# Softmax attention, token-shift mixing, linear attention and gated MLP with residuals

A Trainium2 kernel in Tile, and a series of changes to it. Each change is traced through the code, then its result is given.

The kernel first runs softmax attention tick by tick: `pass1` finds row maxima on PE and VectorE, and `pass2` recomputes the scores, adds the negated maxima by matmul and takes the exponential on ScalarE. The normalised result plus the input is stored in the DRAM tiles `mids`. A second phase streams 512-row blocks through four generators, stage_f, stage_a, stage_b and stage_i, at lags 0, LAG_A, LAG_B and LAG_I periods, and the strings RAMP and FULL give the order in which their parts are traced. `InOrder` keeps PE, ScalarE and VectorE in program order, while GpSimd and the DMAs may be reordered. Slots of the tile pools and dependencies derived from tile accesses order everything else.

## The inputs

The reference program's inputs, by name, type and shape:

~~~text
L0_attn_inputs: float32 [4, 2048, 256]
L0_attn_rotation_params: float32 [16, 16]
L0_attn_entangle_params: float32 [16, 16]
L0_ffn_W_r: float32 [256, 256]
L0_ffn_W_k: float32 [256, 256]
L0_ffn_W_v: float32 [256, 256]
L0_ffn_mu_r: float32 [256]
L0_ffn_mu_k: float32 [256]
L1_attn_wq: float32 [256, 256]
L1_attn_wk: float32 [256, 256]
L1_attn_wv: float32 [256, 256]
L1_attn_w1: float32 [1024, 256]
L1_attn_b1: float32 [1024]
L1_attn_w2: float32 [256, 1024]
L1_attn_b2: float32 [256]
L1_attn_g1: float32 [256]
L1_attn_be1: float32 [256]
L1_attn_g2: float32 [256]
L1_attn_be2: float32 [256]
L1_ffn_w_gate: int32 [768, 256]
L1_ffn_w_up: int32 [768, 256]
L1_ffn_w_down: int32 [256, 768]
~~~

## The kernel

This version passes the check below.

~~~python
from contextlib import ExitStack
import numpy as np
import concourse.bass as bass
import concourse.tile as tile
from concourse import mybir
from concourse._compat import with_exitstack
from concourse.masks import make_identity
FP = mybir.dt.float32
FR = mybir.dt.float32r
I32 = mybir.dt.int32
AF = mybir.ActivationFunctionType
ALU = mybir.AluOpType
AX = mybir.AxisListType
PSUM = bass.MemoryType.PSUM
P = 128
C = 256
CC = C // P
EPS_LN = 1e-5
EPS_ATTN = 1e-6
DEQUANT = float(np.float32(1.0 / 127.0))
HD = 16
GH = 4
HROWS = 64
VW = HD + 1
IB = 512
LEAD = 20
VLAG = 2
class InOrder:
    def __init__(self, tc, engine):
        self._tc, self._engine = tc, engine
    def __getattr__(self, name):
        method = getattr(self._engine, name)
        return lambda *args, **kw: self._tc.keep_in_program_order(method(*args, **kw))
@with_exitstack
def sandwich_kernel(ctx: ExitStack, tc: tile.TileContext, a: dict, out: bass.AP):
    nc = tc.nc
    B, T, _ = a["x"].shape
    NIT = T // P
    NBLK = T // IB
    NTILE = B * NIT
    NG = C // (HD * GH)
    FF = a["w1T"].shape[1]
    HID = a["wgT"].shape[1]
    NF = FF // P
    NHID = HID // P
    const = ctx.enter_context(tc.tile_pool(name="const", bufs=1))
    dram = ctx.enter_context(tc.tile_pool(name="dram", bufs=1, space=bass.MemoryType.DRAM))
    x_rows = a["x"].rearrange("b (t p) c -> p (b t) c", p=P)
    out_rows = out.rearrange("b (t p) c -> p (b t) c", p=P)
    mids = [
        [dram.tile([P, 4, C], FP, tag=f"mid{b}_{k}", name=f"mid{b}_{k}") for k in range(NBLK)]
        for b in range(B)
    ]
    ident = const.tile([P, P], FP, tag="ident", name="ident")
    make_identity(nc, ident)
    neghalf = const.tile([P, NIT], FP, tag="neghalf", name="neghalf")
    nc.gpsimd.memset(neghalf, -0.5)
    qk_scale = const.tile([P, NG], FP, tag="qk_scale", name="qk_scale")
    for i, src in enumerate((a["rot"], a["ent"])):
        nc.scalar.dma_start(
            out=qk_scale[64 * i : 64 * i + 64, :],
            in_=src.rearrange("(n h) d -> (h d) n", h=GH),
        )
    nc.vector.tensor_scalar(
        qk_scale[:64, :], qk_scale[:64, :], 1.0 / float(np.sqrt(HD)), None, ALU.mult
    )
    def vec(name, n):
        t = const.tile([P, n], FP, tag=name, name=name)
        nc.scalar.dma_start(out=t, in_=a[name].rearrange("(c p) -> p c", p=P))
        return t
    mu_r, mu_k = vec("mu_r", CC), vec("mu_k", CC)
    g1, be1, g2, be2 = (vec(n, CC) for n in ("g1", "be1", "g2", "be2"))
    b1 = vec("b1", NF)
    b2 = const.tile([P, C], FP, tag="b2", name="b2")
    nc.scalar.dma_start(out=b2, in_=a["b2"].partition_broadcast(P))
    om_r = const.tile([P, CC], FP, tag="om_r", name="om_r")
    om_k = const.tile([P, CC], FP, tag="om_k", name="om_k")
    for om, mu in ((om_r, mu_r), (om_k, mu_k)):
        nc.vector.tensor_scalar(om, mu, -1.0, 1.0, ALU.mult, ALU.add)
    def weight(pool, name, rows, cols):
        t = pool.tile([P, rows // P, cols], FP, tag=name, name=name)
        nc.scalar.dma_start(out=t, in_=a[name].rearrange("(c p) d -> p c d", p=P))
        return t
    WrT, WkT, WvT, wqT = (weight(const, n, C, C) for n in ("WrT", "WkT", "WvT", "wqT"))
    wkv = const.tile([P, CC, 2 * C], FP, tag="wkv", name="wkv")
    for i, n in enumerate(("wkT", "wvT")):
        nc.scalar.dma_start(
            out=wkv[:, :, i * C : (i + 1) * C], in_=a[n].rearrange("(c p) d -> p c d", p=P)
        )
    w1T = weight(const, "w1T", C, FF)
    w2T = weight(const, "w2T", FF, C)
    def ln_stats(pool, srcs, tag, dve=nc.vector):
        n = len(srcs)
        st = pool.tile([P, n, 6], FP, tag=f"{tag}_st", name=f"{tag}_st")
        mv = pool.tile([P, n, 2], FP, tag=f"{tag}_mv", name=f"{tag}_mv")
        ve = pool.tile([P, n], FP, tag=f"{tag}_ve", name=f"{tag}_ve")
        rs = pool.tile([P, n], FP, tag=f"{tag}_rs", name=f"{tag}_rs")
        for i, s in enumerate(srcs):
            dve.bn_stats(st[:, i, :], s)
            dve.bn_aggr(mv[:, i, :], st[:, i, :])
        dve.tensor_scalar(ve, mv[:, :, 1], EPS_LN, None, ALU.add)
        nc.gpsimd.tensor_tensor(rs, ve, neghalf[:, :n], ALU.pow)
        return mv, rs
    def ln_apply(dst, src, mv, rs, i, dve=nc.vector):
        dve.tensor_scalar(
            dst, src, mv[:, i, 0:1], rs[:, i : i + 1], ALU.subtract, ALU.mult
        )
    with ExitStack() as s:
        att = s.enter_context(tc.tile_pool(name="att", bufs=1))
        att2 = s.enter_context(tc.tile_pool(name="att2", bufs=2))
        ppool = s.enter_context(tc.tile_pool(name="probs", bufs=3))
        ps_1 = s.enter_context(tc.tile_pool(name="ps_1", bufs=3, space=PSUM))
        ps_2 = s.enter_context(tc.tile_pool(name="ps_2", bufs=2, space=PSUM))
        ps_a = s.enter_context(tc.tile_pool(name="ps_a", bufs=1, space=PSUM))
        pe, act, dve = (InOrder(tc, e) for e in (nc.tensor, nc.scalar, nc.vector))
        NGB = B * NG
        STEPS = NIT * NBLK
        xs, xps, qs, ks, xms, picks = {}, [], [], [], [], []
        for r in range(2):
            xp = att.tile([P, NIT, GH * VW + 32 - VW], FP, tag=f"xp{r}", name=f"xp{r}")
            nc.gpsimd.memset(xp, 1.0)
            xps.append(xp)
            qs.append([att.tile([P, T], FR, tag=f"q{r}{p}", name=f"q{r}{p}") for p in range(2)])
            ks.append([att.tile([P, T], FR, tag=f"k{r}{p}", name=f"k{r}{p}") for p in range(2)])
            xm = att.tile([P, 4, P], FR, tag=f"xm{r}", name=f"xm{r}")
            nc.gpsimd.memset(xm.bitcast(FP), 0.0)
            xms.append(xm)
        for p in range(2):
            pick = att.tile([P, P], FR, tag=f"pick{p}", name=f"pick{p}")
            nc.gpsimd.memset(pick.bitcast(FP), 0.0)
            for i in range(2):
                r0 = 64 * i + 32 * p
                nc.gpsimd.memset(pick.bitcast(FP)[r0 : r0 + 2, :], 1.0)
            picks.append(pick)
        stats, maxima, mrows, outs, accs, probs, scores = {}, {}, {}, {}, {}, {}, {}
        def heads(n):
            return xps[n % 2][:, :, : GH * VW].rearrange("p t (h d) -> p t h d", d=VW)
        def load(b):
            xs[b] = att2.tile([P, NIT, C], FP, tag="x", name="x")
            for k in range(NBLK):
                nc.sync.dma_start(
                    out=xs[b][:, 4 * k : 4 * k + 4, :],
                    in_=x_rows[:, b * NIT + 4 * k : b * NIT + 4 * k + 4, :],
                )
        def prep_stats(b, it):
            if it == 0:
                stats[b] = [
                    att2.tile([P, NIT] + more, FP, tag=f"lnx_{t}", name=f"lnx_{t}")
                    for t, more in (("nm", []), ("rs", []), ("mv", [2]), ("st", [6]))
                ]
            nm, rs, mv, st = stats[b]
            dve.bn_stats(st[:, it, :], xs[b][:, it, :])
            dve.bn_aggr(mv[:, it, :], st[:, it, :])
            if it % 4 == 3:
                t = slice(it - 3, it + 1)
                dve.tensor_scalar(nm[:, t], mv[:, t, 0], -1.0, None, ALU.mult)
                nc.gpsimd.tensor_scalar(rs[:, t], mv[:, t, 1], EPS_LN, None, ALU.add)
                nc.gpsimd.tensor_tensor(rs[:, t], rs[:, t], neghalf[:, :4], ALU.pow)
        def prep_x(n, blk):
            b, g = divmod(n, NG)
            nm, rs = stats[b][:2]
            for i in range(4 * blk, 4 * blk + 4):
                nc.gpsimd.tensor_scalar(
                    heads(n)[:, i, :, :HD],
                    xs[b][:, i, g * GH * HD : (g + 1) * GH * HD].rearrange(
                        "p (h d) -> p h d", d=HD
                    ),
                    nm[:, i : i + 1],
                    rs[:, i : i + 1],
                    ALU.add,
                    ALU.mult,
                )
        def prep_xd(n, blk):
            b, g = divmod(n, NG)
            nm, rs = stats[b][:2]
            xd = att.tile([P, 4, 2, GH * HD], FP, tag="xd", name="xd")
            for i in range(4):
                it = 4 * blk + i
                xh = xs[b][:, it, g * GH * HD : (g + 1) * GH * HD]
                nc.gpsimd.tensor_scalar(
                    xd[:, i],
                    xh.unsqueeze(1).broadcast_to([P, 2, GH * HD]),
                    nm[:, it : it + 1],
                    rs[:, it : it + 1],
                    ALU.add,
                    ALU.mult,
                )
            return xd
        def split(n, blk, tick):
            pending[tick] = n, blk, prep_xd(n, blk)
        def prep_qk(n, blk, xd, t):
            for i in range(4):
                pe.transpose(t[:, i, :], xd[:, i].rearrange("p a c -> p (a c)"), ident)
            return lambda: parts_qk(n, blk, t)
        def parts_qk(n, blk, t):
            t = t.rearrange("p i c -> p (i c)")
            scale = qk_scale[:, n % NG : n % NG + 1]
            hi = att2.tile([P, IB], FR, tag="hi", name="hi")
            lo = att2.tile([P, IB], FR, tag="lo", name="lo")
            xe = att.tile([P, IB], FP, tag="xe", name="xe")
            act.activation(hi, t, AF.Copy, scale=scale)
            act.activation(xe, t, AF.Copy, scale=scale)
            nc.gpsimd.tensor_tensor(lo, xe, hi.bitcast(FP), ALU.subtract)
            cols = slice(blk * IB, (blk + 1) * IB)
            for p in range(2):
                for r in range(4):
                    for dst, part, c0 in (
                        (qs[n % 2][p], (hi, lo, hi, lo)[r], 32 * p),
                        (ks[n % 2][p], (hi, hi, lo, lo)[r], 64 + 32 * p),
                    ):
                        nc.sync.dma_start(
                            out=dst.bitcast(FP)[r::4, cols], in_=part.bitcast(FP)[c0 : c0 + 32, :]
                        )
        def product(out, lhs, l0, rhs, r0, half, last):
            rows = slice(HROWS * half, HROWS * (half + 1))
            pe.matmul(
                out, lhsT=lhs[rows, l0 : l0 + P], rhs=rhs[rows, r0 : r0 + IB], start=True, stop=last
            )
        def pass1(st, h):
            n, i = divmod(st, STEPS)
            it, jq = divmod(i, NBLK)
            blk = it // 4
            if it % 4 == 0 and (n, blk) not in maxima:
                maxima[n, blk] = att2.tile([P, 4, GH, NBLK], FP, tag="mx", name="mx")
            t = ps_1.tile([P, IB], FP, tag="s", name="s")
            pair, half = divmod(h, 2)
            product(t, qs[n % 2][pair], it * P, ks[n % 2][pair], jq * IB, half, True)
            dve.tensor_reduce(maxima[n, blk][:, it % 4, h, jq : jq + 1], t, AX.X, ALU.max)
        def pass2(st, h, part):
            n, i = divmod(st, STEPS)
            iq, jt = divmod(i, NIT)
            pair, half = divmod(h, 2)
            if part == 0:
                if half == 0:
                    scores[pair] = ps_2.tile([P, 2, IB], FP, tag="w", name="w")
                product(
                    scores[pair][:, half, :],
                    ks[n % 2][pair],
                    jt * P,
                    qs[n % 2][pair],
                    iq * IB,
                    half,
                    False,
                )
                return
            rows = slice(HROWS * half, HROWS * (half + 1))
            pe.matmul(
                scores[pair][:, half, :],
                lhsT=picks[pair][rows, :],
                rhs=mrows[n, iq][rows, :],
                start=False,
                stop=True,
            )
            if half == 1:
                p = ppool.tile([P, 2, IB], FP, tag=f"p{pair}", name=f"p{pair}")
                act.activation(p, scores.pop(pair), AF.Exp)
                probs[st, pair] = p
        def max_parts(n, blk):
            xm = xms[blk % 2]
            nm = att2.tile([P, 4, 2, 2], FP, tag="nm", name="nm")
            dve.tensor_reduce(
                nm.rearrange("p t a s -> p t (a s)"),
                maxima.pop((n, blk)),
                AX.X,
                ALU.max,
                negate=True,
            )
            parts = xm.rearrange("p t (s a k) -> p t a s k", s=2, a=4)[:, :, :2]
            dve.tensor_copy(parts[..., 0], nm)
            dve.tensor_tensor(
                parts[..., 1], nm, parts.bitcast(FP)[..., 0], ALU.subtract
            )
        def max_rows(n, blk, t):
            xm = xms[blk % 2]
            for i in range(4):
                pe.transpose(t[:, i, :], xm.bitcast(FP)[:, i, :], ident)
            m = att2.tile([P, IB], FR, tag="mrow", name="mrow")
            mrows[n, blk] = m
            return lambda: act.copy(m, t.rearrange("p i c -> p (i c)"))
        def values(st):
            n, i = divmod(st, STEPS)
            iq, jt = divmod(i, NIT)
            if jt == 0:
                accs[n, iq] = ps_a.tile([P, IB], FP, tag="acc", name="acc")
            acc = accs[n, iq]
            for h in range(GH):
                pe.matmul(
                    acc[32 * h : 32 * h + 32, :],
                    lhsT=xps[n % 2][:, jt, h * VW : h * VW + 32],
                    rhs=probs[st, h // 2][:, h % 2, :],
                    start=(jt == 0),
                    stop=(jt == NIT - 1),
                )
            for pair in range(2):
                probs.pop((st, pair))
        def evacuate(n, iq):
            o = att2.tile([P, IB], FP, tag="oT", name="oT")
            act.copy(o, accs.pop((n, iq)))
            return o
        def finish(n, iq, o):
            b, g = divmod(n, NG)
            t = ps_1.tile([P, 4, GH, 32], FP, tag="s", name="ot")
            for i in range(4):
                pe.transpose(
                    t[:, i, :, :].rearrange("p h d -> p (h d)"), o[:, i * P : (i + 1) * P], ident
                )
            rec = att2.tile([P, 4, GH], FP, tag="rec", name="rec")
            dve.reciprocal(rec, t[:, :, :, HD])
            if g == 0 and iq == 0:
                outs[b] = att.tile([P, NIT, C], FP, tag="attn", name="attn")
            dst = outs[b][:, 4 * iq : 4 * iq + 4, g * GH * HD : (g + 1) * GH * HD]
            dve.tensor_tensor(
                dst.rearrange("p i (h d) -> p i h d", d=HD),
                t[:, :, :, :HD],
                rec.unsqueeze(3).broadcast_to([P, 4, GH, HD]),
                ALU.mult,
            )
            if g == NG - 1:
                attn = outs[b][:, 4 * iq : 4 * iq + 4, :]
                st, mv, rs = (
                    att2.tile([P, 4] + more, FP, tag=f"lno_{t}", name=f"lno_{t}")
                    for t, more in (("st", [6]), ("mv", [2]), ("rs", []))
                )
                def sums(i):
                    dve.bn_stats(st[:, i, :], attn[:, i, :])
                    dve.bn_aggr(mv[:, i, :], st[:, i, :])
                def end():
                    nc.gpsimd.tensor_scalar(rs, mv[:, :, 1], EPS_LN, None, ALU.add)
                    nc.gpsimd.tensor_tensor(rs, rs, neghalf[:, :4], ALU.pow)
                    for i in range(4):
                        ln_apply(attn[:, i, :], attn[:, i, :], mv, rs, i, nc.gpsimd)
                    xb = xs[b][:, 4 * iq : 4 * iq + 4, :]
                    nc.gpsimd.tensor_tensor(xb, xb, attn, ALU.add)
                    nc.sync.dma_start(out=mids[b][iq], in_=xb)
                for i in range(4):
                    at(now[0] + 1 + i, lambda i=i: sums(i))
                at(now[0] + 4, end)
        later, now, pending, rows, done = {}, [0], {}, [], []
        def at(tick, fn):
            later.setdefault(tick, []).append(fn)
        load(0)
        load(1)
        for blk in range(NBLK):
            for i in range(4):
                prep_stats(0, 4 * blk + i)
            t = ps_2.tile([P, 2, 4, P], FP, tag="w", name="t")
            prep_qk(0, blk, prep_xd(0, blk), t[:, 1])()
        for blk in range(NBLK):
            prep_x(0, blk)
        for n in range(1, NGB):
            t0 = (n - 1) * STEPS + LEAD + VLAG + 4
            if n % NG == 0:
                if n > NG:
                    at(t0 - 3 * STEPS, lambda b=n // NG: load(b))
                for it in range(NIT):
                    at(t0 - 20 + it, lambda b=n // NG, it=it: prep_stats(b, it))
            for blk in range(NBLK):
                t = (n - 1) * STEPS + 25 + 8 * blk
                at(t - 3, lambda n=n, blk=blk, t=t: split(n, blk, t))
                at(t + 1, lambda n=n, blk=blk: prep_x(n, blk))
        order = (
            ((1, 3), (2, 0), (3, 0), (2, 1), (3, 1), (1, 0))
            + ((1, 1), (2, 2), (3, 2), (2, 3), (1, 2), (3, 3))
        )
        for tick in range(NGB * STEPS + LEAD + VLAG):
            now[0] = tick
            st1, st2 = tick, tick - LEAD
            if st2 >= VLAG:
                st = st2 - VLAG
                values(st)
                if st % NIT == NIT - 1:
                    n, iq = st // STEPS, st % STEPS // NIT
                    done.append((n, iq, evacuate(n, iq)))
            for kind, h in order:
                if kind == 1 and st1 < NGB * STEPS:
                    pass1(st1, h)
                if kind > 1 and 0 <= st2 < NGB * STEPS:
                    pass2(st2, h, kind - 2)
            if st1 < NGB * STEPS and st1 % 16 == 15:
                n, blk = st1 // STEPS, st1 % STEPS // 16
                max_parts(n, blk)
                rows.append((n, blk))
            turned = []
            if (tick % 16 == 1 and rows) or tick in pending:
                t = ps_2.tile([P, 2, 4, P], FP, tag="w", name="t")
                if tick % 16 == 1 and rows:
                    turned.append(max_rows(*rows.pop(), t[:, 0]))
                if tick in pending:
                    turned.append(prep_qk(*pending.pop(tick), t[:, 1]))
            if tick % 16 == 1 and done:
                finish(*done.pop())
            for fn in turned:
                fn()
            for fn in later.pop(tick, []):
                fn()
        finish(*done.pop())
        while later:
            now[0] = min(later)
            for fn in later.pop(now[0]):
                fn()
    pe, act, dve = (InOrder(tc, e) for e in (nc.tensor, nc.scalar, nc.vector))
    wpool = ctx.enter_context(tc.tile_pool(name="wpool", bufs=1))
    wq = {
        n: wpool.tile([P, rows // P, cols], FP, tag=n, name=n)
        for n, rows, cols in (("wgT", C, HID), ("wuT", C, HID), ("wdT", HID, C))
    }
    NB = B * NBLK
    LAG_A, LAG_B, LAG_I = 2, 2 + NBLK, 3 + NBLK
    blocks = ctx.enter_context(tc.tile_pool(name="blocks", bufs=LAG_I + 2))
    quer = ctx.enter_context(tc.tile_pool(name="quer", bufs=LAG_B - LAG_A + 1))
    small = ctx.enter_context(tc.tile_pool(name="small", bufs=LAG_B - LAG_A + 2))
    one = ctx.enter_context(tc.tile_pool(name="one", bufs=1))
    two = ctx.enter_context(tc.tile_pool(name="two", bufs=2))
    three = ctx.enter_context(tc.tile_pool(name="three", bufs=3))
    ps_t = ctx.enter_context(tc.tile_pool(name="ps_t", bufs=2, space=PSUM))
    ps_m = ctx.enter_context(tc.tile_pool(name="ps_m", bufs=4, space=PSUM))
    ps_kv = ctx.enter_context(tc.tile_pool(name="ps_kv", bufs=1, space=PSUM))
    def convert(name):
        wi = one.tile(list(wq[name].shape), I32, tag="gT", name="wi")
        nc.sync.dma_start(out=wi, in_=a[name].rearrange("(c p) d -> p c d", p=P))
        dve.tensor_scalar(wq[name], wi, DEQUANT, None, ALU.mult)
    kvms, vs = [], []
    for r in range(2):
        kvm = one.tile([P, CC, P + 4], FP, tag=f"kvm{r}", name=f"kvm{r}")
        nc.gpsimd.memset(kvm, 0.0)
        kvms.append(kvm)
        v = one.tile([P, CC, P + 4], FP, tag=f"v{r}", name=f"v{r}")
        nc.gpsimd.memset(v, 1.0 / T)
        vs.append(v)
    def mm_tile():
        return ps_m.tile([P, IB], FP, tag="m", name="m")
    def linear(dst, lhs, rhs, n):
        for c in range(n):
            pe.matmul(dst, lhsT=lhs(c), rhs=rhs(c), start=(c == 0), stop=(c == n - 1))
    def sums(src, tag, pool=two):
        return ln_stats(pool, [src[:, i, :] for i in range(4)], tag, dve)
    def apply(dst, src, stats):
        for i in range(4):
            ln_apply(dst[:, i, :], src[:, i, :], *stats, i, dve)
    def norm(dst, src, stats):
        mv, rs = stats
        nb = two.tile([P, 4], FP, tag="nb", name="nb")
        nc.gpsimd.tensor_tensor(nb, mv[:, :, 0], rs, ALU.mult)
        nc.gpsimd.tensor_scalar(nb, nb, -1.0, None, ALU.mult)
        for i in range(4):
            act.activation(
                dst[:, i, :],
                src[:, i, :],
                AF.Identity,
                bias=nb[:, i : i + 1],
                scale=rs[:, i : i + 1],
            )
    def to_channels(src, evac):
        for c in range(CC):
            t = ps_t.tile([P, 4, P], FP, tag="t", name="t")
            for i in range(4):
                pe.transpose(t[:, i, :], src[:, i, c * P : (c + 1) * P], ident)
            evac(c, t.rearrange("p i k -> p (i k)"))
    def block_tile(tag):
        return (three if tag == "h" else two).tile([P, 4, C], FP, tag=tag, name=tag)
    def residual(x, o):
        for i in range(4):
            nc.gpsimd.tensor_tensor(x[:, i, :], x[:, i, :], o[:, i, :], ALU.add)
    def elu1(dst, src, n):
        e = three.tile([P, IB], FP, tag="tmp", name="elu")
        dve.tensor_scalar(e[:, :n], src, 0.0, None, ALU.min)
        act.activation(e[:, :n], e[:, :n], AF.Exp)
        dve.scalar_tensor_tensor(dst, src, 0.0, e[:, :n], ALU.max, ALU.add)
    xs, before, queries, kvacc, tails = {}, {}, {}, {}, {}
    def load(j):
        xs[j] = blocks.tile([P, 4, C], FP, tag="x", name="x")
        nc.sync.dma_start(out=xs[j], in_=mids[j // NBLK][j % NBLK])
    def stage_f(j):
        x = xs[j]
        st = sums(x, "lnf")
        yield "sums"
        h = block_tile("h")
        norm(h, x, st)
        yield "norm"
        hT = one.tile([P, CC, IB + 1], FP, tag="hT", name="hT")
        if j % NBLK == 0:
            dve.memset(hT[:, :, 0:1], 0.0)
        else:
            dve.tensor_copy(hT[:, :, 0:1], tails[j - 1])
        to_channels(h, lambda c, t: act.copy(hT[:, c, 1 : IB + 1], t))
        tails[j] = two.tile([P, CC, 1], FP, tag="tail", name="tail")
        dve.tensor_copy(tails[j], hT[:, :, IB : IB + 1])
        yield "turn"
        mixed = []
        for mu, om, nm in ((mu_k, om_k, "xk"), (mu_r, om_r, "xr")):
            m = one.tile([P, CC, IB], FP, tag=nm, name=nm)
            for c in range(CC):
                w = three.tile([P, IB], FP, tag="tmp", name="shift")
                act.activation(w, hT[:, c, 0:IB], AF.Copy, scale=om[:, c : c + 1])
                dve.scalar_tensor_tensor(
                    m[:, c, :], hT[:, c, 1 : IB + 1], mu[:, c : c + 1], w, ALU.mult, ALU.add
                )
            mixed.append(m)
        xk, xr = mixed
        yield "mix"
        ka = one.tile([P, CC, IB], FP, tag="ka", name="ka")
        for d in range(CC):
            kp = mm_tile()
            linear(kp, lambda c: WkT[:, c, d * P : (d + 1) * P], lambda c: xk[:, c, :], CC)
            act.activation(ka[:, d, :], kp, AF.Relu)
            nc.gpsimd.tensor_tensor(ka[:, d, :], ka[:, d, :], ka[:, d, :], ALU.mult)
            yield f"k{d}"
        r = one.tile([P, 4, C], FP, tag="r", name="r")
        for i in range(4):
            rp = mm_tile()
            linear(
                rp[:, :C], lambda c: xr[:, c, i * P : (i + 1) * P], lambda c: WrT[:, c, :], CC
            )
            act.activation(r[:, i, :], rp[:, :C], AF.Sigmoid)
        yield "r"
        o = block_tile("o")
        for i in range(4):
            vp = mm_tile()
            linear(
                vp[:, :C], lambda c: ka[:, c, i * P : (i + 1) * P], lambda c: WvT[:, c, :], CC
            )
            dve.tensor_tensor(o[:, i, :], vp[:, :C], r[:, i, :], ALU.mult)
        yield "v"
        st = sums(o, "lno")
        yield "osums"
        apply(o, o, st)
        residual(x, o)
        yield "x"
    def affine(dst, g, be):
        return lambda c, t: act.activation(
            dst[:, c, :], t, AF.Identity, bias=be[:, c : c + 1], scale=g[:, c : c + 1]
        )
    def stage_a(j):
        x, k = xs[j], j % NBLK
        before[j] = st = sums(x, "lna", small)
        yield "sums"
        h = block_tile("h")
        norm(h, x, st)
        st = sums(h, "lnz")
        yield "norm"
        norm(h, h, st)
        yield "norm2"
        zT = three.tile([P, CC, IB], FP, tag="zT", name="zT")
        to_channels(h, affine(zT, g1, be1))
        yield "turn"
        queries[j] = QT = quer.tile([P, CC, IB], FP, tag="QT", name="QT")
        for d in range(CC):
            qp = mm_tile()
            linear(qp, lambda c: wqT[:, c, d * P : (d + 1) * P], lambda c: zT[:, c, :], CC)
            elu1(QT[:, d, :], qp, IB)
            yield f"q{d}"
        if k == 0:
            kvacc[0] = [ps_kv.tile([P, P + 4], FP, tag=f"kv{c}", name=f"kv{c}") for c in range(CC)]
        kv = kvacc[0]
        def gather(i, K, V):
            for c in range(CC):
                pe.matmul(
                    kv[c],
                    lhsT=K[:, c * P : (c + 1) * P],
                    rhs=V[:, c, :],
                    start=(k == 0 and i == 0),
                    stop=(k == NBLK - 1 and i == 3),
                )
        last = None
        for i in range(4):
            kvp = mm_tile()
            linear(kvp, lambda c: zT[:, c, i * P : (i + 1) * P], lambda c: wkv[:, c, :], CC)
            K = two.tile([P, C], FP, tag="K", name="K")
            elu1(K, kvp[:, :C], C)
            V = vs[i % 2]
            act.activation(
                V[:, :, :P],
                kvp[:, C:].rearrange("p (c d) -> p c d", c=CC),
                AF.Copy,
                scale=1.0 / T,
            )
            if last:
                gather(*last)
            last = i, K, V
            yield f"kv{i}"
        gather(*last)
        if k == NBLK - 1:
            kvm = kvms[j // NBLK % 2]
            for c in range(CC):
                for g in range(4):
                    rows = slice(32 * g, 32 * g + 32)
                    dve.tensor_copy(kvm[rows, c, rows], kv[c][rows, rows])
                    dve.tensor_copy(
                        kvm[rows, c, P + g : P + g + 1], kv[c][rows, P + g : P + g + 1]
                    )
        yield "kv4"
    def stage_b(j):
        x, kvm, QT = xs[j], kvms[j // NBLK % 2], queries.pop(j)
        mv, rs = before.pop(j)
        hb = one.tile([P, 4, C], FP, tag="hb", name="hb")
        for i in range(4):
            ln_apply(hb[:, i, :], x[:, i, :], mv, rs, i, nc.gpsimd)
        yield "pre"
        for i in range(4):
            mp = mm_tile()
            m3 = mp[:, : CC * (P + 4)].rearrange("p (c k) -> p c k", c=CC)
            for c in range(CC):
                pe.matmul(
                    m3[:, c, :],
                    lhsT=QT[:, c, i * P : (i + 1) * P],
                    rhs=kvm[:, c, :],
                    start=True,
                    stop=True,
                )
            zr = two.tile([P, CC, 4], FP, tag="zr", name="zr")
            dve.tensor_scalar(zr, m3[:, :, P : P + 4], EPS_ATTN / T, None, ALU.add)
            dve.reciprocal(zr, zr)
            msg = three.tile([P, C], FP, tag="msg", name="msg")
            dve.tensor_tensor(
                msg.rearrange("p (c h v) -> p c h v", c=CC, h=4),
                m3[:, :, :P].rearrange("p c (h v) -> p c h v", h=4),
                zr.unsqueeze(3).broadcast_to([P, CC, 4, 32]),
                ALU.mult,
            )
            nc.gpsimd.tensor_tensor(hb[:, i, :], hb[:, i, :], msg, ALU.add)
        yield "msg"
        st = sums(hb, "lnb")
        yield "sums"
        z = block_tile("h")
        norm(z, hb, st)
        yield "norm"
        zT = three.tile([P, CC, IB], FP, tag="zT", name="zT")
        to_channels(z, affine(zT, g2, be2))
        yield "turn"
        hf = one.tile([P, NF, IB], FP, tag="hf", name="hf")
        for f in range(NF):
            fp = mm_tile()
            linear(fp, lambda c: w1T[:, c, f * P : (f + 1) * P], lambda c: zT[:, c, :], CC)
            act.activation(hf[:, f, :], fp, AF.Gelu, bias=b1[:, f : f + 1])
            if f % 2:
                yield f"up{f // 2}"
        o = block_tile("o")
        for i in range(4):
            yp = mm_tile()
            linear(yp[:, :C], lambda f: hf[:, f, i * P : (i + 1) * P], lambda f: w2T[:, f, :], NF)
            dve.tensor_tensor(o[:, i, :], yp[:, :C], b2, ALU.add)
            nc.gpsimd.tensor_tensor(o[:, i, :], o[:, i, :], hb[:, i, :], ALU.add)
            yield f"down{i}"
        st = sums(o, "lno")
        yield "osums"
        apply(o, o, st)
        residual(x, o)
        yield "x"
    def stage_i(j):
        x = xs.pop(j)
        st = sums(x, "lni")
        yield "sums"
        h = block_tile("h")
        norm(h, x, st)
        yield "norm"
        hT = three.tile([P, CC, IB], FP, tag="zT", name="hT")
        to_channels(h, lambda c, t: dve.tensor_copy(hT[:, c, :], t))
        yield "turn"
        gT = one.tile([P, NHID, IB], FP, tag="gT", name="gT")
        for f in range(NHID):
            gp, up = mm_tile(), mm_tile()
            for w, dst in ((wq["wgT"], gp), (wq["wuT"], up)):
                linear(dst, lambda c: w[:, c, f * P : (f + 1) * P], lambda c: hT[:, c, :], CC)
            gs = three.tile([P, IB], FP, tag="tmp", name="gs")
            act.activation(gs, gp, AF.Silu)
            dve.tensor_tensor(gT[:, f, :], gs, up, ALU.mult)
            yield f"gate{f}"
        o = block_tile("o")
        for i in range(4):
            yp = mm_tile()
            linear(
                yp[:, :C],
                lambda f: gT[:, f, i * P : (i + 1) * P],
                lambda f: wq["wdT"][:, f, :],
                NHID,
            )
            act.copy(o[:, i, :], yp[:, :C])
            yield f"down{i}"
        st = sums(o, "lno")
        yield "osums"
        apply(o, o, st)
        residual(x, o)
        nc.sync.dma_start(out=out_rows[:, 4 * j : 4 * j + 4, :], in_=x)
        yield "x"
    FULL = (
        "f:turn i:turn b:msg i:gate0 a:turn last:i.osums f:mix i:gate1 b:sums last:i.x load i:gate2 f:k0 "
        "b:norm i:gate3 f:k1 f:r b:turn i:gate4 b:up0 i:gate5 f:v b:up1 f:osums b:up2 f:x b:up3 "
        "a:q0 next:f.sums b:down0 a:q1 next:a.sums b:down1 next:f.norm b:down2 next:a.norm b:down3 "
        "a:kv0 next:b.pre i:down0 b:osums a:kv1 i:down1 b:x a:kv2 next:a.norm2 i:down2 next:i.sums "
        "a:kv3 i:down3 a:kv4 next:i.norm"
    )
    RAMP = (
        "load f:turn a:turn f:mix a:q0 next:a.sums a:q1 f:k0 next:a.norm f:k1 a:kv0 next:f.sums a:kv1 "
        "next:a.norm2 a:kv2 next:f.norm a:kv3 f:r a:kv4 f:v f:osums f:x next:b.pre"
    )
    MAKE = {"f": (stage_f, 0), "a": (stage_a, LAG_A), "b": (stage_b, LAG_B), "i": (stage_i, LAG_I)}
    live = {}
    def step(p, stage, part):
        make, lag = MAKE[stage]
        j = p - lag
        if not 0 <= j < NB:
            return
        if (stage, j) not in live:
            live[stage, j] = make(j)
        name = next(live[stage, j])
        assert name == part, (stage, j, name, part)
    load(0)
    step(0, "f", "sums")
    step(0, "f", "norm")
    for p in range(NB + LAG_I + 1):
        if p < 3:
            convert(("wgT", "wuT", "wdT")[p])
        for item in (RAMP if p < LAG_B else FULL).split():
            if item == "load":
                if p + 1 < NB:
                    load(p + 1)
                continue
            stage, part = item.split(":")
            at = p
            if stage in ("next", "last"):
                at = p + 1 if stage == "next" else p - 1
                stage, part = part.split(".")
            step(at, stage, part)
_PLAIN = {
    "x": "L0_attn_inputs",
    "rot": "L0_attn_rotation_params",
    "ent": "L0_attn_entangle_params",
    "mu_r": "L0_ffn_mu_r",
    "mu_k": "L0_ffn_mu_k",
    "b1": "L1_attn_b1",
    "b2": "L1_attn_b2",
    "g1": "L1_attn_g1",
    "be1": "L1_attn_be1",
    "g2": "L1_attn_g2",
    "be2": "L1_attn_be2",
}
_TRANSPOSED = {
    "WrT": "L0_ffn_W_r",
    "WkT": "L0_ffn_W_k",
    "WvT": "L0_ffn_W_v",
    "wqT": "L1_attn_wq",
    "wkT": "L1_attn_wk",
    "wvT": "L1_attn_wv",
    "w1T": "L1_attn_w1",
    "w2T": "L1_attn_w2",
    "wgT": "L1_ffn_w_gate",
    "wuT": "L1_ffn_w_up",
    "wdT": "L1_ffn_w_down",
}
def kernel(**inputs):
    import concourse.bacc as bacc
    from concourse.bass_utils import run_bass_kernel_spmd
    nc = bacc.Bacc("TRN2", target_bir_lowering=False, num_devices=1)
    arrays, aps = {}, {}
    def give(name, array):
        array = np.ascontiguousarray(array)
        arrays[f"in_{name}"] = array
        aps[name] = nc.dram_tensor(
            f"in_{name}", array.shape, mybir.dt.from_np(array.dtype), kind="ExternalInput"
        ).ap()
    for name, key in _PLAIN.items():
        give(name, np.asarray(inputs[key]))
    for name, key in _TRANSPOSED.items():
        give(name, np.asarray(inputs[key]).T)
    out = nc.dram_tensor("out", arrays["in_x"].shape, FP, kind="ExternalOutput").ap()
    with tile.TileContext(nc) as tc:
        sandwich_kernel(tc, aps, out)
    r = run_bass_kernel_spmd(nc, [arrays], core_ids=[0])
    return r.results[0]["out"]
~~~

## The check

Each version is built for the chip and then run in the instruction-level simulator with its race detector on. The run must end, and the outputs must be finite and agree with the reference within bounds. A version can fail by a data race (a PSUM bank conflict among them), a semaphore race, a deadlock, NaN or inf, wrong values, a read of memory that it has not written, or a refusal by the build. The simulator fills memory that was never written with NaN and refuses most reads of bytes that still belong to an earlier tile. Tile gives a tile its slot at its first write; tiles of one tag take their slots in the order in which the code first writes them, while other ready work may be reordered; a deadlock over slots is found when the kernel is built.

## Change 1, to the kernel above

~~~diff
--- before.py
+++ after.py
@@ -487,7 +487,7 @@
         dve.tensor_copy(tails[j], hT[:, :, IB : IB + 1])
         yield "turn"
         mixed = []
-        for mu, om, nm in ((mu_k, om_k, "xk"), (mu_r, om_r, "xr")):
+        for mu, om, nm in ((mu_r, om_r, "xr"), (mu_k, om_k, "xk")):
             m = one.tile([P, CC, IB], FP, tag=nm, name=nm)
             for c in range(CC):
                 w = three.tile([P, IB], FP, tag="tmp", name="shift")
@@ -496,7 +496,7 @@
                     m[:, c, :], hT[:, c, 1 : IB + 1], mu[:, c : c + 1], w, ALU.mult, ALU.add
                 )
             mixed.append(m)
-        xk, xr = mixed
+        xr, xk = mixed
         yield "mix"
         ka = one.tile([P, CC, IB], FP, tag="ka", name="ka")
         for d in range(CC):
@@ -540,7 +540,7 @@
         yield "norm"
         norm(h, h, st)
         yield "norm2"
-        zT = three.tile([P, CC, IB], FP, tag="zT", name="zT")
+        zT = two.tile([P, CC, IB], FP, tag="zT", name="zT")
         to_channels(h, affine(zT, g1, be1))
         yield "turn"
         queries[j] = QT = quer.tile([P, CC, IB], FP, tag="QT", name="QT")
@@ -592,7 +592,7 @@
     def stage_b(j):
         x, kvm, QT = xs[j], kvms[j // NBLK % 2], queries.pop(j)
         mv, rs = before.pop(j)
-        hb = one.tile([P, 4, C], FP, tag="hb", name="hb")
+        hb = two.tile([P, 4, C], FP, tag="hb", name="hb")
         for i in range(4):
             ln_apply(hb[:, i, :], x[:, i, :], mv, rs, i, nc.gpsimd)
         yield "pre"
@@ -624,7 +624,7 @@
         z = block_tile("h")
         norm(z, hb, st)
         yield "norm"
-        zT = three.tile([P, CC, IB], FP, tag="zT", name="zT")
+        zT = two.tile([P, CC, IB], FP, tag="zT", name="zT")
         to_channels(z, affine(zT, g2, be2))
         yield "turn"
         hf = one.tile([P, NF, IB], FP, tag="hf", name="hf")
@@ -653,7 +653,7 @@
         h = block_tile("h")
         norm(h, x, st)
         yield "norm"
-        hT = three.tile([P, CC, IB], FP, tag="zT", name="hT")
+        hT = two.tile([P, CC, IB], FP, tag="zT", name="hT")
         to_channels(h, lambda c, t: dve.tensor_copy(hT[:, c, :], t))
         yield "turn"
         gT = one.tile([P, NHID, IB], FP, tag="gT", name="gT")
@@ -683,15 +683,15 @@
         nc.sync.dma_start(out=out_rows[:, 4 * j : 4 * j + 4, :], in_=x)
         yield "x"
     FULL = (
-        "f:turn i:turn b:msg i:gate0 a:turn last:i.osums f:mix i:gate1 b:sums last:i.x load i:gate2 f:k0 "
-        "b:norm i:gate3 f:k1 f:r b:turn i:gate4 b:up0 i:gate5 f:v b:up1 f:osums b:up2 f:x b:up3 "
-        "a:q0 next:f.sums b:down0 a:q1 next:a.sums b:down1 next:f.norm b:down2 next:a.norm b:down3 "
-        "a:kv0 next:b.pre i:down0 b:osums a:kv1 i:down1 b:x a:kv2 next:a.norm2 i:down2 next:i.sums "
-        "a:kv3 i:down3 a:kv4 next:i.norm"
+        "b:msg f:turn i:turn i:gate0 a:turn f:mix i:gate1 b:sums i:gate2 f:k0 b:norm i:gate3 f:k1 "
+        "b:turn i:gate4 i:gate5 f:r b:up0 f:v b:up1 f:osums b:up2 f:x b:up3 a:q0 b:down0 a:q1 "
+        "next:a.sums b:down1 b:down2 next:a.norm b:down3 a:kv0 next:b.pre i:down0 b:osums a:kv1 "
+        "i:down1 b:x a:kv2 next:a.norm2 i:down2 next:i.sums a:kv3 next:f.sums i:down3 a:kv4 "
+        "next:i.norm next:f.norm i:osums i:x"
     )
     RAMP = (
-        "load f:turn a:turn f:mix a:q0 next:a.sums a:q1 f:k0 next:a.norm f:k1 a:kv0 next:f.sums a:kv1 "
-        "next:a.norm2 a:kv2 next:f.norm a:kv3 f:r a:kv4 f:v f:osums f:x next:b.pre"
+        "f:turn f:mix a:turn a:q0 a:q1 f:k0 f:k1 a:kv0 a:kv1 f:r a:kv2 f:v a:kv3 next:f.sums a:kv4 "
+        "f:osums next:f.norm f:x next:a.sums next:a.norm next:a.norm2 next:b.pre"
     )
     MAKE = {"f": (stage_f, 0), "a": (stage_a, LAG_A), "b": (stage_b, LAG_B), "i": (stage_i, LAG_I)}
     live = {}
@@ -704,23 +704,22 @@
             live[stage, j] = make(j)
         name = next(live[stage, j])
         assert name == part, (stage, j, name, part)
-    load(0)
+    for j in range(2):
+        load(j)
     step(0, "f", "sums")
     step(0, "f", "norm")
-    for p in range(NB + LAG_I + 1):
+    for p in range(NB + LAG_I):
         if p < 3:
             convert(("wgT", "wuT", "wdT")[p])
         for item in (RAMP if p < LAG_B else FULL).split():
-            if item == "load":
-                if p + 1 < NB:
-                    load(p + 1)
-                continue
             stage, part = item.split(":")
-            at = p
-            if stage in ("next", "last"):
-                at = p + 1 if stage == "next" else p - 1
+            if stage == "next":
                 stage, part = part.split(".")
-            step(at, stage, part)
+                step(p + 1, stage, part)
+            else:
+                step(p, stage, part)
+        if p + 2 < NB:
+            load(p + 2)
 _PLAIN = {
     "x": "L0_attn_inputs",
     "rot": "L0_attn_rotation_params",
~~~

The change reorders FULL and RAMP, loads blocks two periods ahead, swaps the mix order, moves zT and hT from `three` to `two` and hb from `one` to `two`, and shortens the loop. Two things are to be checked: whether `b:turn` can get its zT slot given that `i:gate4` and `i:gate5` follow it, and whether `blocks` has a free slot at each `load(p + 2)`.

All zT tiles and stage_i's hT tiles now share the 2 slots of the tag zT in `two`, first written in the order `i:turn`, `a:turn`, `b:turn`. At `b:turn` one slot holds hT, read through `i:gate5`, and the other stage_a's zT, read through `a:kv3`. The `affine` activations therefore hold ACT until PE has finished `i:gate5`. PE gets there without ACT: the eight transposes fill the 2 slots of ps_t, and `i:gate4` and `i:gate5` need 2 `mm_tile()` each, exactly the 4 slots of ps_m. Every earlier ps_t and ps_m tile is evacuated by instructions traced before `b:turn`. hT is then released and ACT continues.

With NBLK = 4, `blocks` has LAG_I + 2 = 9 slots. At the end of period p, `i:x` has traced the store of block p - 7, and blocks p - 6 to p + 1 hold 8 slots. `load(p + 2)` takes the ninth once that store has finished.

The mix list and its unpacking are swapped together. Pool sizes cancel: `two` gains 16 KiB, `one` loses 4 and `three` 12. Block NB - 1 reaches `i:x` in period NB + LAG_I - 1, which runs.

Verdict: it passes the check.

Result: the version passed the check.

## Change 2, to the kernel above

~~~diff
--- before.py
+++ after.py
@@ -704,10 +704,11 @@
             live[stage, j] = make(j)
         name = next(live[stage, j])
         assert name == part, (stage, j, name, part)
-    load(0)
+    for j in range(2):
+        load(j)
     step(0, "f", "sums")
     step(0, "f", "norm")
-    for p in range(NB + LAG_I + 1):
+    for p in range(NB + LAG_I):
         if p < 3:
             convert(("wgT", "wuT", "wdT")[p])
         for item in (RAMP if p < LAG_B else FULL).split():
~~~

The change loads blocks 0 and 1 before the loop, keeps the `load` items in RAMP and FULL, and ends the loop one period earlier. Two things are to be checked: whether the second `load(1)` leaves xs[1] and the slots of `blocks` in order, and whether stage_i reaches its "osums" and "x" parts for block NB - 1 within the periods that run.

RAMP still begins with `load`, so at p = 0 block 1 is loaded again and `xs[1]` is rebound to a second tile. No instruction reads the first tile, so its slot is released once its own DMA has landed. The reader `next:f.sums` comes after the `load` item and uses the second tile. `blocks` has 9 slots with NBLK = 4, and in FULL each `load` follows `last:i.x`, when at most 8 blocks are held. The extra tile disturbs nothing.

FULL finishes stage_i one period late. `i:turn` through `i:down3` run at p, but "osums" and "x" are reached only through `last:i.osums` and `last:i.x`, which call `step` with p - 1. Block NB - 1 has its gates and down projections at p = NB - 1 + LAG_I, so its last two parts need p = NB + LAG_I. `range(NB + LAG_I)` stops at NB + LAG_I - 1, where the `last:` items serve block NB - 2.

The generator of block NB - 1 thus stays suspended after "down3". Its `nc.sync.dma_start(out=out_rows[:, 4 * j : 4 * j + 4, :], in_=x)` is never issued, and the last 512 rows of the last batch are never written. The simulator leaves NaN there.

Verdict: it produces NaN or inf.

Result: the version produced NaN or inf.

~~~text
output 0 (4, 2048, 256): relative error nan (under 2e-2 is asked for); farthest at (3, 1536, 0): nan for -2.3946549892425537; 131072 of 2097152 elements are not finite
~~~

## Change 3, to the kernel above

~~~diff
--- before.py
+++ after.py
@@ -624,7 +624,7 @@
         z = block_tile("h")
         norm(z, hb, st)
         yield "norm"
-        zT = three.tile([P, CC, IB], FP, tag="zT", name="zT")
+        zT = two.tile([P, CC, IB], FP, tag="zT", name="zT")
         to_channels(z, affine(zT, g2, be2))
         yield "turn"
         hf = one.tile([P, NF, IB], FP, tag="hf", name="hf")
@@ -653,7 +653,7 @@
         h = block_tile("h")
         norm(h, x, st)
         yield "norm"
-        hT = three.tile([P, CC, IB], FP, tag="zT", name="hT")
+        hT = two.tile([P, CC, IB], FP, tag="zT", name="hT")
         to_channels(h, lambda c, t: dve.tensor_copy(hT[:, c, :], t))
         yield "turn"
         gT = one.tile([P, NHID, IB], FP, tag="gT", name="gT")
~~~

The change allocates zT in stage_b and hT in stage_i from the pool `two`, while zT in stage_a stays in `three`. Two things are to be checked: whether SBUF holds the slots of the tag zT in both pools beside everything else, and whether the two slots in `two` are released in time for each `b:turn` and `i:turn`.

A tag has its own slots in each pool, and stage_a still calls `three.tile` with tag zT. So `three` keeps 3 × (4 for h + 2 for tmp + 4 for zT + 1 for msg) = 33 KiB per partition, while `two` adds 2 × 4 KiB for the zT tiles of stage_b and stage_i. With NBLK = 4, NHID = 6 and NF = 8, the SBUF pools opened before `three` are const 29.9, wpool 18, blocks 36, quer 20, small 1.1, `one` 56.2 and `two`, which grows from 12.1 to 20.1 KiB. Their sum is 181.2. The Trainium skill's page on SBUF gives about 208 KiB usable, so under 27 KiB are left when `three = ctx.enter_context(tc.tile_pool(name="three", bufs=3))` asks for 33. Without the 8 KiB in `two` there were less than 35, enough by under 2.

The two slots in `two` serve two tiles per period. hT is last read in `i:gate5` and stage_b's zT in `b:up3`, both traced before the next period's `i:turn` and `b:turn`, so they are released in time. Space alone decides: the build cannot place `three`.

Verdict: the build refuses it.

Result: the version was refused by the build.

~~~text
ValueError: Not enough space for pool "three" with 33 kb per partition, max_allocated=0 in MemoryType.SB. There was 26.625 kb per partition left
  Pool allocated at kernel.py:414
  line 767, in kernel: sandwich_kernel(tc, aps, out)
~~~

## Change 4, on top of change 1

~~~diff
--- before.py
+++ after.py
@@ -592,7 +592,7 @@
     def stage_b(j):
         x, kvm, QT = xs[j], kvms[j // NBLK % 2], queries.pop(j)
         mv, rs = before.pop(j)
-        hb = two.tile([P, 4, C], FP, tag="hb", name="hb")
+        hb = one.tile([P, 4, C], FP, tag="hb", name="hb")
         for i in range(4):
             ln_apply(hb[:, i, :], x[:, i, :], mv, rs, i, nc.gpsimd)
         yield "pre"
~~~

The change allocates hb in stage_b from the pool `one` instead of `two`, leaving the tag a single slot. Two things are to be checked: whether every read of a block's hb, up to the additions in `b:down3`, comes before the first write by `next:b.pre`, and whether the instructions that release hb can finish without waiting on instructions queued behind that write.

FULL has `b:down3 a:kv0 next:b.pre`. A block's hb is written in `pre`, updated in place in `b:msg`, read by VectorE in `b:sums` and by ACT in `b:norm`, and last read by `nc.gpsimd.tensor_tensor(o[:, i, :], o[:, i, :], hb[:, i, :], ALU.add)` in `b:down0` to `b:down3`. All of these are traced before the first `ln_apply` into the next hb. That write needs the only slot, so it waits until every one of these accesses has finished.

The last additions need o from VectorE, which needs the PE sums of hf. hf was filled by the Gelu activations up to `b:up3`, and ps_m tiles are freed by evacuations traced earlier. The tag o has 2 slots in `two`; before `b:down0` its earlier owners end at `f:x` of this period and `i:x` of the previous one. The wait of `b:turn` for a zT slot ends with the matmuls of `i:gate5`, which read no hb. None of these depends on `next:b.pre` or on anything after it, so no circle forms.

In SBUF `two` loses 8 KiB and `one` gains 4, so the pools still fit.

Verdict: it passes the check.

Result: the version passed the check.
